# A change to a kernel

A Trainium2 kernel in Tile for eight cores. Each change is traced through the code before it is run; then its result is given, and at the end why.

## The inputs

From the reference program:

~~~python
kernel_name = 'mk_adaln_ffn_d2_seqx_r8_e472f6'
~~~

The reference program's inputs, by name, type and shape, before any split over the cores:

~~~text
x: bfloat16 [32, 128, 128]
cond_1024: bfloat16 [32, 128]
L0_cond_gate_w: bfloat16 [384, 4]
L0_cond_gate_b: bfloat16 [4]
L0_cond_time_w: bfloat16 [128, 8]
L0_cond_time_b: bfloat16 [8]
L0_cond_ew1: bfloat16 [4, 128, 512]
L0_cond_eb1: bfloat16 [4, 512]
L0_cond_ew2: bfloat16 [4, 512, 128]
L0_cond_eb2: bfloat16 [4, 128]
L0_cond_sw1: bfloat16 [128, 512]
L0_cond_sb1: bfloat16 [512]
L0_cond_sw2: bfloat16 [512, 128]
L0_cond_sb2: bfloat16 [128]
L0_ffn_w_router: bfloat16 [128, 8]
L0_ffn_w_gating: bfloat16 [128, 8]
L0_ffn_w_gate: bfloat16 [8, 128, 512]
L0_ffn_w_up: bfloat16 [8, 128, 512]
L0_ffn_w_down: bfloat16 [8, 512, 128]
L1_cond_W_router: bfloat16 [8, 256]
L1_cond_router_bias: bfloat16 [8]
L1_cond_s_w1: bfloat16 [2, 256, 128]
L1_cond_s_w3: bfloat16 [2, 256, 128]
L1_cond_s_w2: bfloat16 [2, 128, 256]
L1_cond_r_w1: bfloat16 [8, 128, 128]
L1_cond_r_w2: bfloat16 [8, 128, 128]
L1_ffn_U1: bfloat16 [128, 32]
L1_ffn_V1: bfloat16 [32, 512]
L1_ffn_b1: bfloat16 [512]
L1_ffn_U2: bfloat16 [512, 32]
L1_ffn_V2: bfloat16 [32, 128]
L1_ffn_b2: bfloat16 [128]
~~~

## The kernel

This version passes the check below.

~~~python
import numpy as np
import ml_dtypes
import concourse.bass as bass
from concourse import mybir
BF = mybir.dt.bfloat16
F32 = mybir.dt.float32
ACT = mybir.ActivationFunctionType
OP = mybir.AluOpType
AX = mybir.AxisListType
ET = mybir.EngineType
SHARD = ("core_a", "core_b", "hbm")
NB, L, D, F, E0, E1 = 4, 128, 128, 512, 4, 8
HD, WR = 42, 84
GROUPS = [(0, 2), (2, 1), (3, 1)]
def input_shard_spec():
    return {"x": (SHARD, None, None), "cond_1024": (SHARD, None)}
def kernel(tc, ins, outs):
    nc = tc.nc
    ins = {k: v[tuple(slice(None) for _ in v.shape)] for k, v in ins.items()}
    out = outs[0][:, :, :]
    V, S, PE, GP, SY = nc.vector, nc.scalar, nc.tensor, nc.gpsimd, nc.sync
    cst = np.zeros((128, 128 + 3), np.float32)
    cst[:, :128] = np.eye(128)
    cst[:HD, 128] = 1.0
    cst[HD:WR, 129] = 1.0
    cst[WR:, 130] = 1.0
    cst_d = nc.inline_tensor(cst.astype(ml_dtypes.bfloat16), name="ident_seg")
    with (
        tc.sbuf_pool(name="wp", bufs=1) as wp,
        tc.sbuf_pool(name="sp", bufs=2) as sp,
        tc.psum_pool(name="pm", bufs=5) as pm,
        tc.psum_pool(name="pa", bufs=2) as pa,
        tc.psum_pool(name="ps", bufs=1) as psm,
        tc.manual_schedule(engines={ET.PE, ET.Activation, ET.DVE, ET.SP, ET.Pool}),
        nc.allow_low_precision(reason="bf16 matmul operands"),
        nc.allow_non_contiguous_dma(reason="small rows"),
    ):
        def mm_tile(shape, dt=F32):
            return pm.tile(shape, dt, name="mm", tag="mm")
        def sm_tile(shape, dt=F32):
            return psm.tile(shape, dt, name="sm", tag="sm")
        def wt(shape, dt, name):
            return wp.tile(shape, dt, name=name)
        xt = wt([128, NB, D], BF, "xt")
        SY.dma_start(out=xt[:], in_=ins["x"].rearrange("b l d -> l b d"))
        cs = wt([128, 131], BF, "cs")
        S.dma_start(out=cs[:], in_=cst_d[:])
        ident, seg = cs[:, 0:128], cs[:, 128:131]
        wz = wt([128, 512], BF, "wz")
        V.memset(wz[:], 0.0)
        ones = wt([128, 128], F32, "ones")
        V.memset(ones[:], 1.0)
        warm = wt([128, 1], F32, "warm")
        S.activation(out=warm[:], in_=ones[:, 0:1], func=ACT.Gelu_apprx_tanh)
        bTb = wt([128, 5, 4], BF, "bTb")
        bT = wt([128, 5, 4], F32, "bT")
        colb = wt([128, 9], BF, "colb")
        condT = colb[:, 0:4]
        rows = wt([16, 128], BF, "rows")
        w1a = wt([128, 5, F], BF, "w1a")
        w2a = wt([128, 5, 4, D], BF, "w2a")
        w1 = {e: w1a[:, e, :] for e in range(5)}
        w2 = {e: w2a[:, e] for e in range(5)}
        def load_w1(e, n=1):
            if e == 4:
                SY.dma_start(out=w1a[:, 4, :], in_=ins["L0_cond_sw1"])
            else:
                SY.dma_start(out=w1a[:, e:e + n, :], in_=ins["L0_cond_ew1"][e:e + n].rearrange("e d f -> d e f"))
        def load_w2(e, n=1):
            if e == 4:
                SY.dma_start(out=w2a[:, 4], in_=ins["L0_cond_sw2"].rearrange("(p c) d -> p c d", c=4))
            else:
                SY.dma_start(out=w2a[:, e:e + n], in_=ins["L0_cond_ew2"][e:e + n].rearrange("e (p c) d -> p e c d", c=4))
        load_w1(4)
        SY.dma_start(out=bTb[:, 4, :], in_=ins["L0_cond_sb1"].rearrange("(p c) -> p c", c=4))
        SY.dma_start(out=colb[:, 0:4], in_=ins["cond_1024"].rearrange("b d -> d b"))
        load_w1(0)
        SY.dma_start(out=bTb[:, 0:4, :], in_=ins["L0_cond_eb1"].rearrange("e (p c) -> p e c", c=4))
        load_w2(4)
        load_w1(3)
        load_w1(1, 2)
        load_w2(0)
        load_w2(3)
        load_w2(1, 2)
        gw = wt([128, 3, 4], BF, "gw")
        GP.dma_start(out=gw[:], in_=ins["L0_cond_gate_w"].rearrange("(s d) e -> d s e", s=3))
        tw = wt([128, 8], BF, "tw")
        GP.dma_start(out=tw[:], in_=ins["L0_cond_time_w"])
        gtb = wt([128, 20], BF, "gtb")
        GP.dma_start(out=gtb[:, 0:4], in_=ins["L0_cond_gate_b"].partition_broadcast(128))
        GP.dma_start(out=gtb[:, 4:12], in_=ins["L0_cond_time_b"].partition_broadcast(128))
        GP.dma_start(out=colb[:, 4:8], in_=ins["L0_cond_eb2"].rearrange("b d -> d b"))
        GP.dma_start(out=colb[:, 8:9], in_=ins["L0_cond_sb2"].unsqueeze(1))
        wrg = wt([128, 2, 8], BF, "wrg")
        GP.dma_start(out=wrg[:, 0, :], in_=ins["L0_ffn_w_router"])
        GP.dma_start(out=wrg[:, 1, :], in_=ins["L0_ffn_w_gating"])
        GP.dma_start(out=rows[:], in_=ins["L1_cond_W_router"].rearrange("e (h d) -> (e h) d", h=2))
        GP.dma_start(out=gtb[:, 12:20], in_=ins["L1_cond_router_bias"].partition_broadcast(128))
        u1 = wt([128, 32], BF, "u1")
        GP.dma_start(out=u1[:], in_=ins["L1_ffn_U1"])
        u2 = wt([128, 4, 32], BF, "u2")
        GP.dma_start(out=u2[:], in_=ins["L1_ffn_U2"].rearrange("(p c) r -> p c r", c=4))
        v2 = wt([32, 128], BF, "v2")
        GP.dma_start(out=v2[:], in_=ins["L1_ffn_V2"])
        v1 = wt([128, F], BF, "v1")
        for j in range(4):
            GP.dma_start(out=v1[32 * j:32 * j + 32, :], in_=ins["L1_ffn_V1"])
        b2r = wt([128, 2, 128], BF, "b2r")
        V.memset(b2r[:], 0.0)
        for j in range(2):
            GP.dma_start(out=b2r[0:1, j, :], in_=ins["L1_ffn_b2"].unsqueeze(0))
        bz = wt([128, 128], BF, "bz")
        V.memset(bz[:], 0.0)
        pick = wt([128, 3, 512], BF, "pick")
        V.memset(pick[:, 0:2, :], 0.0)
        V.memset(pick[:, 2, :], 0.0)
        for c in range(4):
            V.memset(pick[32 * c:32 * c + 1, c // 2, 256 * (c % 2):256 * (c % 2) + 256], 1.0)
            V.memset(pick[32 * c:32 * c + 1, 2, 128 * c:128 * c + 128], 1.0)
            GP.dma_start(out=bz[32 * c:32 * c + 1, :], in_=ins["L1_ffn_b1"].rearrange("(p c) -> c p", c=4)[c:c + 1])
        wga = wt([128, E1, F], BF, "wga")
        wua = wt([128, E1, F], BF, "wua")
        wda = wt([128, E1, 4, D], BF, "wda")
        wg = [wga[:, e, :] for e in range(E1)]
        wu = [wua[:, e, :] for e in range(E1)]
        wd = [wda[:, e] for e in range(E1)]
        def load_g(e):
            SY.dma_start(out=wga[:, e:e + 2, :], in_=ins["L0_ffn_w_gate"][e:e + 2].rearrange("e d f -> d e f"))
        def load_u(e):
            SY.dma_start(out=wua[:, e:e + 2, :], in_=ins["L0_ffn_w_up"][e:e + 2].rearrange("e d f -> d e f"))
        def load_d(e):
            SY.dma_start(out=wda[:, e:e + 2], in_=ins["L0_ffn_w_down"][e:e + 2].rearrange("e (p c) d -> p e c d", c=4))
        rw1T = wt([128, 1, 8 * 128], BF, "rw1T")
        sw13T = [wt([128, 1, 512], BF, f"sw13T{i}") for i in range(2)]
        rw2 = wt([128, 8, 128], BF, "rw2")
        sw2 = wt([128, 2, 256], BF, "sw2")
        load_g(0)
        load_u(0)
        load_d(0)
        SY.dma_start_transpose(out=rw1T[:], in_=ins["L1_cond_r_w1"].rearrange("e f d -> (e f) d"))
        SY.dma_start_transpose(out=sw13T[0][:], in_=ins["L1_cond_s_w1"].rearrange("e f d -> (e f) d"))
        SY.dma_start_transpose(out=sw13T[1][:], in_=ins["L1_cond_s_w3"].rearrange("e f d -> (e f) d"))
        load_g(2)
        load_u(2)
        load_d(2)
        SY.dma_start(out=rw2[:], in_=ins["L1_cond_r_w2"].rearrange("e d f -> d e f"))
        SY.dma_start(out=sw2[:], in_=ins["L1_cond_s_w2"].rearrange("e d f -> d e f"))
        for e in (4, 6):
            load_g(e)
            load_u(e)
            load_d(e)
        def ch(w, c):
            return w.rearrange("d (p c) -> d c p", c=4)[:, c, :]
        def keep_warm(n, bank="mm"):
            p = pa.tile([128, 512], F32, name="acc", tag="acc") if bank == "acc" else (sm_tile if bank == "sm" else mm_tile)([128, 512])
            for _ in range(n):
                PE.matmul(p[:], lhsT=wz[:, 0:128], rhs=wz[:], start=True, stop=True, skip_group_check=True)
        keep_warm(4)
        xps = mm_tile([128, NB, 128], BF)
        for b in range(NB):
            PE.transpose(xps[:, b, :], xt[:, b, :], ident)
        xT = wt([128, NB, L], BF, "xT")
        V.tensor_copy(out=xT[:, 0:2, :], in_=xps[:, 0:2, :])
        S.activation(out=xT[:, 2:4, :], in_=xps[:, 2:4, :], func=ACT.Copy)
        agg = sm_tile([128, 3, NB])
        for b in range(NB):
            PE.matmul(agg[:, :, b], lhsT=xt[:, b, :], rhs=seg, start=True, stop=True, skip_group_check=True)
        V.tensor_copy(out=bT[:, 4, :], in_=bTb[:, 4, :])
        aggs = wt([128, 3, NB], F32, "aggs")
        V.tensor_copy(out=aggs[:], in_=agg[:])
        acc_c = [pa.tile([128, 2, L], F32, name="acc", tag="acc") for h in range(2)]
        hA = {e: wt([128, 4, NB, L], BF, f"hA{e}") for e in range(5)}
        def a_up(e, c):
            p = mm_tile([128, NB, L])
            PE.matmul(p[:], lhsT=ch(w1[e], c), rhs=xT[:], start=True, stop=True)
            S.activation(out=hA[e][:, c], in_=p[:], func=ACT.Gelu_apprx_tanh, bias=bT[:, e, c:c + 1])
        def a_up_half(e, h, c0):
            lo = HD if e == 2 else 0
            p = mm_tile([128, 2, 2, L - lo])
            for j in range(2):
                PE.matmul(p[:, j], lhsT=ch(w1[e], c0 + j), rhs=xT[:, 2 * h:2 * h + 2, lo:L], start=True, stop=True, skip_group_check=True)
            for j in range(2):
                S.activation(out=hA[e][:, c0 + j, 2 * h:2 * h + 2, lo:L], in_=p[:, j], func=ACT.Gelu_apprx_tanh, bias=bT[:, e, c0 + j:c0 + j + 1])
        def a_scale(e, bs, eng=V):
            for b in bs:
                eng.tensor_scalar(out=hA[e][:, :, b, :], in0=hA[e][:, :, b, :], scalar1=wbe[:, b, e:e + 1], scalar2=None, op0=OP.mult)
        def a_scale_chunk(e, h, c):
            hv = hA[e][:, c, 2 * h:2 * h + 2, HD:L]
            V.tensor_tensor(out=hv, in0=hv, in1=wbe[:, 2 * h:2 * h + 2, e:e + 1].to_broadcast([128, 2, L - HD]), op=OP.mult)
        def a_down(e, h, c):
            for lo, hi in {1: [(0, HD), (WR, L)], 2: [(HD, L)]}.get(e, [(0, L)]):
                PE.matmul(acc_c[h][:, :, lo:hi], lhsT=w2[e][:, c, :], rhs=hA[e][:, c, 2 * h:2 * h + 2, lo:hi], start=e == 4 and c == 0,
                          stop=e == 2 and c == 3, skip_group_check=True)
        def a_down2(e, c):
            a_down(e, 0, c)
            a_down(e, 1, c)
        th = wt([128, 4], F32, "th")
        S.activation(out=th[:], in_=condT, func=ACT.Tanh, scale=0.5)
        for c in range(2):
            a_up(4, c)
        for c in range(2, 4):
            a_up(4, c)
        V.tensor_copy(out=bT[:, 0:4, :], in_=bTb[:, 0:4, :])
        gws = wt([128, 3, 4], F32, "gws")
        V.tensor_scalar(out=gws[:, 0:2, :], in0=gw[:, 1:3, :], scalar1=1.0 / 86, scalar2=None, op0=OP.mult)
        V.tensor_tensor(out=gws[:, 2, :], in0=gws[:, 0, :], in1=gws[:, 1, :], op=OP.add)
        V.scalar_tensor_tensor(out=gws[:], in0=gw[:, 0, :].unsqueeze(1).to_broadcast([128, 3, 4]), scalar=1.0 / 128, in1=gws[:], op0=OP.mult, op1=OP.add)
        prod = wt([128, 80], F32, "prod")
        pg3 = wt([128, 3, 16], F32, "pg3")
        V.tensor_tensor(
            out=pg3.rearrange("p s (b e) -> p s b e", b=4),
            in0=aggs.unsqueeze(3).to_broadcast([128, 3, 4, 4]), in1=gws.unsqueeze(2).to_broadcast([128, 3, 4, 4]), op=OP.mult)
        sc = wt([128, 4], F32, "sc")
        V.scalar_tensor_tensor(out=sc[:], in0=th[:], scalar=1.0, in1=condT, op0=OP.add, op1=OP.mult)
        V.tensor_tensor(out=pg3[:, 0], in0=pg3[:, 0], in1=pg3[:, 1], op=OP.add)
        pm_ = wt([128, 4, 8], F32, "pm_")
        V.scalar_tensor_tensor(
            out=pm_[:], in0=sc.unsqueeze(2).to_broadcast([128, 4, 8]), scalar=0.5, in1=tw.unsqueeze(1).to_broadcast([128, 4, 8]), op0=OP.mult, op1=OP.mult)
        V.scalar_tensor_tensor(out=pg3[:, 2].rearrange("p (b e) -> p b e", e=4), in0=gtb[:, 0:4].unsqueeze(1).to_broadcast([128, 4, 4]), scalar=1.0 / 128,
                               in1=pg3[:, 2].rearrange("p (b e) -> p b e", e=4), op0=OP.mult, op1=OP.add)
        V.scalar_tensor_tensor(out=prod[:, 16:48].rearrange("p (b k) -> p b k", k=8), in0=gtb[:, 4:12].unsqueeze(1).to_broadcast([128, 4, 8]), scalar=1.0 / 128,
                               in1=pm_[:], op0=OP.mult, op1=OP.add)
        V.tensor_tensor(out=prod[:, 0:16], in0=pg3[:, 0], in1=pg3[:, 2], op=OP.add)
        a_up(0, 0)
        a_up(0, 1)
        a_down2(4, 0)
        lps = sm_tile([128, 48])
        PE.matmul(lps[:], lhsT=ones[:], rhs=prod[:, 0:48], start=True, stop=True)
        lg = wt([128, 48], F32, "lg")
        V.tensor_copy(out=lg[:], in_=lps[:])
        md = lg[:, 16:48].rearrange("p (b k) -> p b k", k=8)
        g4 = wt([128, 4, 4], F32, "g4")
        V.scalar_tensor_tensor(out=g4[:], in0=md[:, :, 0:4], scalar=1.0, in1=lg[:, 0:16].rearrange("p (b e) -> p b e", e=4), op0=OP.add, op1=OP.mult)
        V.tensor_tensor(out=g4[:], in0=g4[:], in1=md[:, :, 4:8], op=OP.add)
        a_up(0, 2)
        a_down2(4, 1)
        def exp_parts(shape, tag, power):
            t = sp.tile(shape, F32, name=tag + "t", tag=tag + "t")
            r = sp.tile(shape, F32, name=tag + "r", tag=tag + "r")
            def on_act(src):
                S.activation(out=t[:], in_=src, func=ACT.Tanh, scale=0.5 / power)
            def on_dve(dst):
                V.tensor_scalar(out=r[:], in0=t[:], scalar1=-1.0, scalar2=1.0, op0=OP.mult, op1=OP.add)
                V.reciprocal(out=r[:], in_=r[:])
                V.scalar_tensor_tensor(out=r[:], in0=t[:], scalar=1.0, in1=r[:], op0=OP.add, op1=OP.mult)
                k = power
                while k > 1:
                    V.tensor_tensor(out=dst if k == 2 else r[:], in0=r[:], in1=r[:], op=OP.mult)
                    k //= 2
            return on_act, on_dve
        S4 = [128, 4, 4]
        m1 = wt([128, 4], F32, "m1")
        V.tensor_reduce(out=m1[:], in_=g4[:], axis=AX.X, op=OP.max)
        gd = wt(S4, F32, "gd")
        V.tensor_tensor(out=gd[:], in0=g4[:], in1=m1.unsqueeze(2).to_broadcast(S4), op=OP.subtract)
        a_up(0, 3)
        a_down2(4, 2)
        a_up_half(3, 0, 0)
        ex_act, ex_dve = exp_parts(S4, "ge", 2)
        ex_act(gd[:])
        a_down2(4, 3)
        a_up_half(3, 0, 2)
        a_up_half(1, 0, 0)
        gq = wt(S4, F32, "gq")
        V.tensor_scalar(out=gq[:], in0=gd[:], scalar1=0.0, scalar2=-3.0e38, op0=OP.is_ge, op1=OP.mult)
        V.tensor_tensor(out=gq[:], in0=gq[:], in1=gd[:], op=OP.add)
        m2 = wt([128, 4], F32, "m2")
        V.tensor_reduce(out=m2[:], in_=gq[:], axis=AX.X, op=OP.max)
        sel = wt(S4, F32, "sel")
        V.tensor_tensor(out=sel[:], in0=gd[:], in1=m2.unsqueeze(2).to_broadcast(S4), op=OP.is_ge)
        ex = wt(S4, F32, "ex")
        ex_dve(ex[:])
        z = wt([128, 2, 4], F32, "z")
        V.tensor_tensor(out=sel[:], in0=sel[:], in1=ex[:], op=OP.mult)
        V.tensor_reduce(out=z[:, 0, :], in_=ex[:], axis=AX.X, op=OP.add)
        V.tensor_reduce(out=z[:, 1, :], in_=sel[:], axis=AX.X, op=OP.add)
        V.scalar_tensor_tensor(out=z[:, 0, :], in0=z[:, 0, :], scalar=1e-8, in1=z[:, 1, :], op0=OP.mult, op1=OP.add)
        V.reciprocal(out=z[:, 0, :], in_=z[:, 0, :])
        wbe = wt(S4, F32, "wbe")
        V.tensor_tensor(out=wbe[:], in0=sel[:], in1=z[:, 0, :].unsqueeze(2).to_broadcast(S4), op=OP.mult)
        eb2T, sb2T = colb[:, 4:8], colb[:, 8:9]
        pb = wt(S4, F32, "pb")
        GP.tensor_tensor(out=pb[:], in0=wbe[:], in1=eb2T.unsqueeze(1).to_broadcast(S4), op=OP.mult)
        cb = wt([128, 4, 3], F32, "cb")
        GP.tensor_tensor(out=cb[:, :, 0], in0=pb[:, :, 0], in1=pb[:, :, 3], op=OP.add)
        GP.tensor_tensor(out=cb[:, :, 0], in0=cb[:, :, 0], in1=sb2T.to_broadcast([128, 4]), op=OP.add)
        GP.tensor_tensor(out=cb[:, :, 1], in0=cb[:, :, 0], in1=pb[:, :, 2], op=OP.add)
        GP.tensor_tensor(out=cb[:, :, 0], in0=cb[:, :, 0], in1=pb[:, :, 1], op=OP.add)
        GP.tensor_tensor(out=cb[:, :, 2], in0=cb[:, :, 0], in1=pb[:, :, 2], op=OP.add)
        wrgf = wt([128, 16], F32, "wrgf")
        GP.tensor_copy(out=wrgf[:, 0:8], in_=wrg[:, 0, :])
        GP.tensor_scalar(out=wrgf[:, 8:16], in0=wrg[:, 1, :], scalar1=10.0, scalar2=None, op0=OP.mult)
        a_scale(0, range(4))
        keep_warm(2, "sm")
        a_up_half(1, 0, 2)
        a_scale(3, (0, 1))
        keep_warm(2, "sm")
        a_up_half(2, 0, 0)
        a_scale(1, (0, 1))
        a_up_half(2, 0, 2)
        a_up_half(3, 1, 0)
        a_up_half(3, 1, 2)
        for c in range(4):
            a_down2(0, c)
        for c in range(4):
            a_down(3, 0, c)
        a_up_half(1, 1, 0)
        for c in range(4):
            a_down(1, 0, c)
        a_up_half(1, 1, 2)
        for c in range(4):
            a_scale_chunk(2, 0, c)
            a_down(2, 0, c)
        ru = wt([128, 12, 32], BF, "ru")
        u2T = wt([32, 4, 128], BF, "u2T")
        uv = wt([128, 4, 128], BF, "uv")
        wrxf = wt([128, 8], F32, "wrxf")
        def prep_w():
            p = sm_tile([128, 16], BF)
            PE.transpose(p[:], rows[:], ident[0:16, 0:16])
            wrx = p.rearrange("p (e h) -> p h e", h=2)
            V.tensor_copy(out=wrxf[:], in_=wrx[:, 0, :])
            V.tensor_tensor(
                out=prod[:, 48:80].rearrange("p (b k) -> p b k", k=8),
                in0=condT.unsqueeze(2).to_broadcast([128, 4, 8]), in1=wrx[:, 1, :].unsqueeze(1).to_broadcast([128, 4, 8]), op=OP.mult)
        def prep_u():
            p = mm_tile([128, 12, 32])
            for e in range(8):
                PE.matmul(p[:, e, :], lhsT=rw2[:, e, :], rhs=u1[:], start=True, stop=True, skip_group_check=True)
            for e in range(4):
                PE.matmul(p[:, 8 + e, :], lhsT=sw2[:, e // 2, 128 * (e % 2):128 * (e % 2) + 128], rhs=u1[:], start=True, stop=True, skip_group_check=True)
            S.activation(out=ru[:, 0:8, :], in_=p[:, 0:8, :], func=ACT.Copy, scale=0.25)
            S.activation(out=ru[:, 8:12, :], in_=p[:, 8:12, :], func=ACT.Copy, scale=0.125)
        def prep_t():
            p = mm_tile([32, 4, 128], BF)
            for c in range(4):
                PE.transpose(p[:, c, :], u2[:, c, :], ident)
            S.activation(out=u2T[:], in_=p[:], func=ACT.Copy)
        def prep_v():
            p = mm_tile([128, 4, 128])
            for c in range(4):
                PE.matmul(p[:, c, :], lhsT=u2T[:, c, :], rhs=v2[:], start=True, stop=True, skip_group_check=True)
            S.activation(out=uv[:], in_=p[:], func=ACT.Copy)
        def rw1c(e):
            return rw1T[:, 0, 128 * e:128 * e + 128]
        def sw13c(i, k):
            return sw13T[i][:, 0, 128 * k:128 * k + 128]
        c32 = wt([128, NB, L], F32, "c32")
        cT = wt([128, NB, L], BF, "cT")
        cw = wt([128, NB, 8], BF, "cw")
        def b_entry(h):
            b0 = 2 * h
            bs = slice(b0, b0 + 2)
            f = lambda nm, sh: wt(sh, F32, f"{nm}{h}")
            m, d, t, r, e_ = f("em", [128, 4]), f("ed", [128, 4, 8]), f("et", [128, 4, 8]), f("er", [128, 4, 8]), f("ee", [128, 2, 2, 8])
            p_, z2, s_, q_ = f("ep", [128, 2, 8]), f("ez", [128, 2, 2]), f("es", [128, 2]), f("eq", [128, 2])
            ev_ = e_.rearrange("p b h e -> p (b h) e")
            st = {}
            def bias():
                a = acc_c[h]
                V.tensor_tensor(
                    out=c32[:, bs, 0:126].rearrange("p b (s l) -> p b s l", s=3),
                    in0=a[:, :, 0:126].rearrange("p b (s l) -> p b s l", s=3),
                    in1=cb[:, bs].unsqueeze(3).to_broadcast([128, 2, 3, 42]), op=OP.add)
                V.tensor_tensor(out=c32[:, bs, 126:128], in0=a[:, :, 126:128], in1=cb[:, bs, 2:3].to_broadcast([128, 2, 2]), op=OP.add)
            def logits():
                lp = st["lp"] = sm_tile([128, 4, 8])
                for b in range(2):
                    PE.matmul(lp[:, 2 * b:2 * b + 2, :], lhsT=c32[:, b0 + b, :], rhs=wrgf[:], start=True, stop=True, skip_group_check=True)
            yield bias
            yield logits
            yield lambda: V.tensor_copy(out=cT[:, bs], in_=c32[:, bs])
            yield lambda: V.tensor_reduce(out=m[:], in_=st["lp"][:], axis=AX.X, op=OP.max)
            yield lambda: V.tensor_tensor(out=d[:], in0=st["lp"][:], in1=m.unsqueeze(2).to_broadcast([128, 4, 8]), op=OP.subtract)
            yield lambda: S.activation(out=t[:], in_=d[:], func=ACT.Tanh, scale=0.25)
            yield lambda: V.tensor_scalar(out=r[:], in0=t[:], scalar1=-1.0, scalar2=1.0, op0=OP.mult, op1=OP.add)
            yield lambda: V.reciprocal(out=r[:], in_=r[:])
            yield lambda: V.scalar_tensor_tensor(out=r[:], in0=t[:], scalar=1.0, in1=r[:], op0=OP.add, op1=OP.mult)
            yield lambda: V.tensor_tensor(out=ev_, in0=r[:], in1=r[:], op=OP.mult)
            yield lambda: V.tensor_tensor(out=p_[:], in0=e_[:, :, 0, :], in1=e_[:, :, 1, :], op=OP.mult)
            yield lambda: V.tensor_reduce(out=z2[:], in_=e_[:], axis=AX.X, op=OP.add)
            yield lambda: V.tensor_reduce(out=s_[:], in_=p_[:], axis=AX.X, op=OP.add)
            yield lambda: V.scalar_tensor_tensor(out=q_[:], in0=z2[:, :, 0], scalar=1e-9, in1=z2[:, :, 1], op0=OP.mult, op1=OP.mult)
            yield lambda: V.tensor_tensor(out=s_[:], in0=s_[:], in1=q_[:], op=OP.add)
            yield lambda: V.reciprocal(out=s_[:], in_=s_[:])
            yield lambda: V.tensor_tensor(out=cw[:, bs], in0=p_[:], in1=s_.unsqueeze(2).to_broadcast([128, 2, 8]), op=OP.mult)
        entry0, entry1 = list(b_entry(0)), list(b_entry(1))
        entry0[0]()
        a_up_half(2, 1, 0)
        entry0[1]()
        a_scale(3, (2, 3), GP)
        entry0[2]()
        for fn in entry0[3:6]:
            fn()
        a_up_half(2, 1, 2)
        S.activation(out=warm[:], in_=ones[:, 0:1], func=ACT.Silu)
        a_scale(1, (2, 3), GP)
        sgs, hs, csc = {}, {}, {}
        def where(i):
            g = 0 if i < 16 else i // 8 - 1
            b0, nb = GROUPS[g]
            return (g, nb * L, i // 2, i % 2 * 2, 2) if g == 0 else (g, L, i % 8, 0, 4)
        def tokens(t, g):
            b0, nb = GROUPS[g]
            return t[:, b0:b0 + nb].rearrange("p b l -> p (b l)")
        def b_gate(i):
            g, n, e, c0, nc_ = where(i)
            p = mm_tile([128, nc_, n])
            for j in range(nc_):
                PE.matmul(p[:, j, :], lhsT=ch(wg[e], c0 + j), rhs=tokens(cT, g), start=True, stop=True, skip_group_check=True)
            sgs[i] = sp.tile([128, nc_, n], BF, name="sg", tag="sg", bufs=20)
            S.activation(out=sgs[i][:], in_=p[:], func=ACT.Silu)
        def b_bcast(k):
            g, n, e, _, _ = where(4 * k)
            b0, nb = GROUPS[g]
            ne = 512 // n
            p = mm_tile([128, ne, nb, L])
            for j in range(ne):
                for b in range(nb):
                    PE.matmul(p[:, j, b, :], lhsT=cw[:, b0 + b, e + j:e + j + 1].to_broadcast([128, 128]), rhs=ident, start=True, stop=True, skip_group_check=True)
            t = csc[k] = sp.tile([128, ne, n], BF, name="csc", tag="csc", bufs=3)
            V.tensor_tensor(out=t[:], in0=p.rearrange("p e b l -> p e (b l)"), in1=tokens(cT, g).unsqueeze(1).to_broadcast([128, ne, n]), op=OP.mult)
        cwd, cwb = {}, {}
        def b_spread(h, e0):
            d = cwd[h] = nc.dram_tensor(f"cwd{h}", [2, 8, L], BF, kind="Internal")
            SY.dma_start(out=d[:, :, :].rearrange("b e l -> l (b e)"), in_=cw[:, 2 * h:2 * h + 2, :].rearrange("p b e -> p (b e)"))
            t = cwb[h] = wt([128, 2, 8 - e0, L], BF, f"cwb{h}")
            for b in range(2):
                SY.dma_start(out=t[:, b], in_=d[b, e0:8, :].rearrange("e l -> (e l)").partition_broadcast(128))
        def b_scaled(k):
            g, n, e, _, _ = where(4 * k)
            b0, nb = GROUPS[g]
            ne = 512 // n
            t = csc[k] = sp.tile([128, ne, n], BF, name="csc", tag="csc", bufs=3)
            if g == 0:
                for b in range(2):
                    GP.tensor_tensor(out=t[:, :, b * L:(b + 1) * L], in0=cwb[0][:, b, e - 4:e - 2, :], in1=cT[:, b, :].unsqueeze(1).to_broadcast([128, 2, L]), op=OP.mult)
            else:
                e = 4 * (k % 2)
                GP.tensor_tensor(out=t[:], in0=cwb[1][:, b0 - 2, e:e + 4, :], in1=cT[:, b0, :].unsqueeze(1).to_broadcast([128, 4, L]), op=OP.mult)
        def b_up(i, via_act=False):
            g, n, e, c0, nc_ = where(i)
            p = mm_tile([128, nc_, n])
            for j in range(nc_):
                PE.matmul(p[:, j, :], lhsT=ch(wu[e], c0 + j), rhs=csc[i // 4][:, e % (512 // n), :], start=True, stop=True, skip_group_check=True)
            hs[i] = sp.tile([128, nc_, n], BF, name="hB", tag="hB", bufs=4)
            if via_act:
                t = sp.tile([128, nc_, n], BF, name="usb", tag="usb")
                S.activation(out=t[:], in_=p[:], func=ACT.Copy)
                V.tensor_tensor(out=hs[i][:], in0=t[:], in1=sgs[i][:], op=OP.mult)
            else:
                V.tensor_tensor(out=hs[i][:], in0=p[:], in1=sgs[i][:], op=OP.mult)
        accs = {}
        def b_down(i):
            g, n, e, c0, nc_ = where(i)
            if e == 0 and c0 == 0:
                accs[g] = pa.tile([128, n], F32, name="acc", tag="acc")
            for j in range(nc_):
                PE.matmul(accs[g][:], lhsT=wd[e][:, c0 + j, :], rhs=hs[i][:, j, :], start=e == 0 and c0 + j == 0, stop=e == 7 and c0 + j == 3)
        x1, x1b, hr, gates, gdt, gds, PT, hD = {}, {}, {}, {}, {}, {}, {}, {}
        def c_x1(g):
            N = GROUPS[g][1] * L
            xv = tokens(xT, g)
            x1[g] = wt([128, N], F32, f"x1{g}")
            V.tensor_tensor(out=x1[g][:], in0=accs[g][:], in1=xv, op=OP.add)
            x1b[g] = wt([128, N], BF, f"x1b{g}")
            V.tensor_copy(out=x1b[g][:], in_=x1[g][:])
            hr[g] = wt([128, 16, N], BF, f"hr{g}")
        def c_route(g):
            b0, nb = GROUPS[g]
            shp = [128, nb, 8]
            f = lambda nm, sh=shp: wt(sh, F32, f"{nm}{g}")
            t, u, q, s, se, mx, mk = f("rt"), f("ruu"), f("rqq"), f("rss"), f("rse"), f("rmx"), f("rmk")
            dn, hh, aa = f("rdn", [128, nb]), f("rhh", [128, nb]), f("raa", [128, nb])
            st = {}
            s12 = wt([128, nb, 12], F32, f"rsx{g}")
            GP.memset(s12[:, :, 8:12], 1.0)
            gates[g] = s12
            def cond_part():
                lp = st["lp"] = sm_tile([128, nb, 8])
                PE.matmul(lp.rearrange("p b e -> p (b e)"), lhsT=ones[:], rhs=prod[:, 48 + 8 * b0:48 + 8 * (b0 + nb)], start=True, stop=False, skip_group_check=True)
            def logits():
                lp = st["lp"]
                for b in range(nb):
                    PE.matmul(lp[:, b, :], lhsT=x1[g][:, b * L:(b + 1) * L], rhs=wrxf[:], start=False, stop=True, skip_group_check=True)
            yield cond_part
            yield logits
            def tanh():
                S.activation(out=t[:], in_=st["lp"][:], func=ACT.Tanh, scale=0.25)
                S.activation(out=u[:], in_=t[:], func=ACT.Square, bias=1.0)
            yield tanh
            yield lambda: V.tensor_tensor(out=q[:], in0=t[:], in1=t[:], op=OP.mult)
            yield lambda: V.tensor_scalar(out=q[:], in0=q[:], scalar1=2.0, scalar2=2.0, op0=OP.mult, op1=OP.add)
            yield lambda: V.reciprocal(out=q[:], in_=q[:])
            yield lambda: V.tensor_tensor(out=s[:], in0=u[:], in1=q[:], op=OP.mult)
            yield lambda: V.tensor_tensor(out=se[:], in0=s[:], in1=gtb[:, 12:20].unsqueeze(1).to_broadcast(shp), op=OP.add)
            for b in range(nb):
                yield lambda b=b: V.max(out=mx[:, b, :], in_=se[:, b, :])
            for b in range(nb):
                yield lambda b=b: V.scalar_tensor_tensor(out=mk[:, b, :], in0=se[:, b, :], scalar=mx[:, b, 1:2], in1=s[:, b, :], op0=OP.is_ge, op1=OP.mult,
                                                         accum_out=dn[:, b:b + 1])
            yield lambda: V.tensor_scalar(out=hh[:], in0=dn[:], scalar1=1e-9, scalar2=1e30, op0=OP.is_le, op1=OP.mult)
            yield lambda: V.tensor_tensor(out=q[:], in0=se[:], in1=mx[:, :, 1:2].to_broadcast(shp), op=OP.is_ge)
            yield lambda: V.scalar_tensor_tensor(out=aa[:], in0=dn[:], scalar=1e-9, in1=hh[:], op0=OP.add, op1=OP.add)
            yield lambda: V.scalar_tensor_tensor(out=q[:], in0=q[:], scalar=0.5e-30, in1=hh.unsqueeze(2).to_broadcast(shp), op0=OP.mult, op1=OP.mult)
            yield lambda: V.reciprocal(out=aa[:], in_=aa[:])
            for b in range(nb):
                yield lambda b=b: V.scalar_tensor_tensor(out=s12[:, b, 0:8], in0=mk[:, b, :], scalar=aa[:, b:b + 1], in1=q[:, b, :], op0=OP.mult, op1=OP.add)
        def c_shared(g, i, silu):
            n = GROUPS[g][1] * L
            k = 512 // n
            a, b = mm_tile([128, k, n]), mm_tile([128, k, n])
            for m_, p in ((0, a), (1, b)):
                for j in range(k):
                    PE.matmul(p[:, j, :], lhsT=sw13c(m_, k * i + j), rhs=x1b[g][:], start=True, stop=True, skip_group_check=True)
            t = sp.tile([128, k, n], BF, name="cth", tag="cth")
            o = hr[g][:, 8 + k * i:8 + k * i + k, :]
            if silu:
                S.activation(out=t[:], in_=a[:], func=ACT.Silu)
                V.tensor_tensor(out=o, in0=b[:], in1=t[:], op=OP.mult)
            else:
                S.activation(out=t[:], in_=a[:], func=ACT.Tanh, scale=0.5)
                u = sp.tile([128, k, n], BF, name="cus", tag="cus")
                S.activation(out=u[:], in_=a[:], func=ACT.Copy, scale=0.5)
                v = sp.tile([128, k, n], BF, name="cvs", tag="cvs")
                S.activation(out=v[:], in_=b[:], func=ACT.Copy)
                def products(eng):
                    eng.tensor_tensor(out=o, in0=v[:], in1=u[:], op=OP.mult)
                    eng.tensor_tensor(out=hr[g][:, 12 + k * i:12 + k * i + k, :], in0=o, in1=t[:], op=OP.mult)
                if g == 1:
                    products(GP)
                return products
        def c_routed(g, i):
            n = GROUPS[g][1] * L
            k = 512 // n
            p = mm_tile([128, k, n])
            for j in range(k):
                PE.matmul(p[:, j, :], lhsT=rw1c(k * i + j), rhs=x1b[g][:], start=True, stop=True, skip_group_check=True)
            S.activation(out=hr[g][:, k * i:k * i + k, :], in_=p[:], func=ACT.Gelu)
        def c_down(g, b):
            p = mm_tile([128, 12, 32])
            for k in range(12):
                two = g > 0 and k >= 8
                PE.matmul(p[:, k, :], lhsT=hr[g][:, k, b * L:(b + 1) * L], rhs=ru[:, k, :], start=True, stop=not two, skip_group_check=True)
                if two:
                    PE.matmul(p[:, k, :], lhsT=hr[g][:, k + 4, b * L:(b + 1) * L], rhs=ru[:, k, :], start=False, stop=True, skip_group_check=True)
            if g == 0:
                t = gdt[g, b] = wt([128, 8, 32], BF, f"gdt{g}{b}")
                V.tensor_tensor(out=t[:], in0=p[:, 0:8, :], in1=gates[g][:, b, 0:8].unsqueeze(2).to_broadcast([128, 8, 32]), op=OP.mult)
                u = gds[b] = wt([128, 4, 32], BF, f"gds{b}")
                S.activation(out=u[:], in_=p[:, 8:12, :], func=ACT.Copy)
            else:
                t = gdt[g, b] = wt([128, 12, 32], BF, f"gdt{g}{b}")
                V.tensor_tensor(out=t[:], in0=p[:], in1=gates[g][:, b, :].unsqueeze(2).to_broadcast([128, 12, 32]), op=OP.mult)
        def c_turn(g):
            b0, nb = GROUPS[g]
            p = mm_tile([128, nb * L]) if g == 0 else pa.tile([128, nb * L], F32, name="acc", tag="acc")
            for b in range(nb):
                for q in range(3):
                    PE.matmul(p[:, b * L:(b + 1) * L], lhsT=(gds[b] if g == 0 and q == 2 else gdt[g, b][:, 4 * q:4 * q + 4, :]).rearrange("p e r -> p (e r)"), rhs=ident,
                              start=q == 0, stop=q == 2, skip_group_check=True)
            PT[g] = wt([128, nb * L], BF, f"PT{g}")
            if g == 0:
                S.activation(out=PT[g][:], in_=p[:], func=ACT.Copy)
            else:
                V.tensor_copy(out=PT[g][:], in_=p[:])
        zp = {}
        def d_bias(g):
            n = GROUPS[g][1] * L
            for k in range(n // 128):
                zp[g, k] = (sm_tile if g == 2 else mm_tile)([128, 512 // n, n])
                PE.matmul(zp[g, k].rearrange("p c n -> p (c n)"), lhsT=bz[:], rhs=pick[:, k if n == 256 else 2, :], start=True, stop=False, skip_group_check=True)
        def d_hidden(g):
            n = GROUPS[g][1] * L
            m = 512 // n
            hD[g] = wt([128, 4, n], BF, f"hD{g}")
            for k in range(n // 128):
                p = zp[g, k]
                for j in range(m):
                    PE.matmul(p[:, j, :], lhsT=ch(v1, m * k + j), rhs=PT[g][:], start=False, stop=j == m - 1, skip_group_check=True)
                S.activation(out=hD[g][:, m * k:m * k + m, :], in_=p[:], func=ACT.Gelu_apprx_tanh)
        o = {}
        op_ = {}
        two = lambda a, j: a.rearrange("p (t j) -> p j t", j=2)[:, j, :]
        def d_start(g, pool=None):
            m = GROUPS[g][1] * L // 2
            p = op_[g] = mm_tile([m, 2, 128])
            PE.matmul(p.rearrange("p j d -> p (j d)"), lhsT=pick[:, 0, 0:m], rhs=b2r.rearrange("p j d -> p (j d)"), start=True, stop=False, skip_group_check=True)
            for j in range(2):
                PE.matmul(p[:, j, :], lhsT=two(x1b[g], j), rhs=ident, start=False, stop=False, skip_group_check=True)
        def d_out(g):
            m = GROUPS[g][1] * L // 2
            p = op_[g]
            step = 2 if g == 0 else 4
            for c0 in range(0, 4, step):
                for j in range(2):
                    for c in range(c0, c0 + step):
                        PE.matmul(p[:, j, :], lhsT=two(hD[g][:, c, :], j), rhs=uv[:, c, :], start=False, stop=c == 3, skip_group_check=True)
            o[g] = wt([m, 2, 128], BF, f"o{g}")
            if g == 1:
                S.activation(out=o[g][:], in_=p[:], func=ACT.Copy)
            else:
                V.tensor_copy(out=o[g][:], in_=p[:])
        side = {}
        def at(i, *fs):
            side.setdefault(i, []).extend(fs)
        for i, f in enumerate((prep_u, prep_t, prep_v, prep_w)):
            at(3 + i, f)
        at(0, entry1[1])
        at(1, *entry1[3:6])
        for i in range(5):
            at(2 + i, *entry1[6 + 2 * i:8 + 2 * i])
        at(7, entry1[16], lambda: b_spread(1, 0))
        at(18, lambda: c_x1(0))
        route0 = list(c_route(0))
        at(18, route0[0])
        at(20, *route0[1:3])
        at(20, lambda: c_shared(0, 0, True))
        at(21, lambda: c_shared(0, 1, True))
        for i in range(8):
            at(21 + i, *route0[3 + 2 * i:5 + 2 * i])
        for i in range(4):
            at(23 + i, lambda i=i: c_routed(0, i))
        at(26, lambda: c_x1(1))
        route1 = list(c_route(1))
        at(28, *route1[0:3])
        at(28, lambda: c_shared(1, 0, False))
        at(29, lambda: c_routed(1, 0), lambda: c_routed(1, 1))
        for i in range(3):
            at(29 + i, *route1[3 + 3 * i:6 + 3 * i])
        at(30, lambda: c_down(0, 0), lambda: c_down(0, 1))
        for c in range(4):
            a_down(3, 1, c)
        b_gate(0)
        b_gate(1)
        b_gate(2)
        for fn in entry0[6:]:
            fn()
        for c in range(4):
            a_down(1, 1, c)
        b_spread(0, 4)
        b_gate(3)
        b_bcast(0)
        b_gate(4)
        for c in range(4):
            a_scale_chunk(2, 1, c)
            a_down(2, 1, c)
        b_gate(5)
        entry1[0]()
        entry1[2]()
        gates_out = 6
        for i in range(32):
            while gates_out < min(32, 6 + (5 * (i + 1)) // 4):
                b_gate(gates_out)
                gates_out += 1
            if i % 4 == 1 and i // 4 + 2 < 8:
                b_scaled(i // 4 + 2)
            if i == 1:
                b_bcast(1)
            b_up(i)
            if i >= 2:
                b_down(i - 2)
            for fn in side.get(i, []):
                fn()
        b_down(30)
        route2 = list(c_route(2))
        route2[0]()
        c_turn(0)
        b_down(31)
        c_x1(2)
        for fn in route2[1:3]:
            fn()
        products = c_shared(2, 0, False)
        c_routed(2, 0)
        c_routed(2, 1)
        S.activation(out=warm[:], in_=ones[:, 0:1], func=ACT.Gelu_apprx_tanh)
        rest1, rest2 = route1[12:], route2[3:]
        for i in range(max(len(rest1), len(rest2))):
            for r in (rest1, rest2):
                if i < len(r):
                    r[i]()
            if i == 8:
                products(V)
                c_down(1, 0)
        d_bias(0)
        d_hidden(0)
        keep_warm(2, "acc")
        c_down(2, 0)
        d_bias(1)
        d_bias(2)
        d_start(0)
        c_turn(1)
        c_turn(2)
        d_hidden(1)
        d_hidden(2)
        d_start(1)
        d_out(0)
        d_out(1)
        d_start(2)
        d_out(2)
        ev = [wt([nb * L // 2, 8, 2 * 128], BF, f"ev{g}") for g, (b0, nb) in enumerate(GROUPS)]
        ng = range(len(GROUPS))
        with tc.collective(replica_groups=[list(range(8))], shared_outs=[ev[g][:] for g in ng], sems=len(GROUPS)) as cc:
            inc = [cc.remote_dma_broadcast_einops(ev[g][:], o[g].rearrange("p j d -> p (j d)"), remote_sem=cc.sems[g], repeat="R p f -> S p R f") for g in ng]
            for g in ng:
                cc.wait_inc(cc.sems[g], inc[g], acquire=[ev[g][:]])
        ov = out.rearrange("(r b) l d -> r (b l) d", b=NB)
        for g, (b0, nb) in enumerate(GROUPS):
            SY.dma_start(out=ov[:, b0 * L:(b0 + nb) * L, :].rearrange("r (p j) d -> p r (j d)", j=2), in_=ev[g][:])
~~~

## The check

Each version is built for the chip and then run in the instruction-level simulator with its race detector on. The run must end, and the outputs must be finite and agree with the reference within bounds. A version can fail by a data race, a semaphore race, a deadlock, NaN or inf, wrong values, a read of memory that it has not written, or a refusal by the build. The simulator fills memory that was never written with NaN and refuses most reads of bytes that still belong to an earlier tile. Tile gives a tile its slot at its first write; tiles of one tag take their slots in the order in which the code first writes them, while other ready work may be reordered; a deadlock over slots is found when the kernel is built. The race detector takes semaphore waits and drains, with what follows from them, as order. Queue order serves between TensorE's matmuls and transposes, except in the row-tile case below; on another engine it does not order a compute instruction's write after an earlier compute instruction's read, whatever the distance. It also counts as data races, when nothing orders them, two engines on one PSUM bank and 32-partition quadrant, reads included; two matmuls from different row tiles of one tiling mode into one bank and quadrant; and two Pool instructions in which different Q7 cores both read or both write the same 16 partitions, the cores being counted from each operand's start partition. A wait on an engine's compute instruction covers its earlier compute instructions. Most reads of SBUF or PSUM bytes last written under another tensor's name are refused, padding included.

## Change 1, to the kernel above

~~~diff
--- before.py
+++ after.py
@@ -107,8 +107,6 @@
             GP.dma_start(out=v1[32 * j:32 * j + 32, :], in_=ins["L1_ffn_V1"])
         b2r = wt([128, 2, 128], BF, "b2r")
         V.memset(b2r[:], 0.0)
-        for j in range(2):
-            GP.dma_start(out=b2r[0:1, j, :], in_=ins["L1_ffn_b2"].unsqueeze(0))
         bz = wt([128, 128], BF, "bz")
         V.memset(bz[:], 0.0)
         pick = wt([128, 3, 512], BF, "pick")
@@ -117,7 +115,6 @@
         for c in range(4):
             V.memset(pick[32 * c:32 * c + 1, c // 2, 256 * (c % 2):256 * (c % 2) + 256], 1.0)
             V.memset(pick[32 * c:32 * c + 1, 2, 128 * c:128 * c + 128], 1.0)
-            GP.dma_start(out=bz[32 * c:32 * c + 1, :], in_=ins["L1_ffn_b1"].rearrange("(p c) -> c p", c=4)[c:c + 1])
         wga = wt([128, E1, F], BF, "wga")
         wua = wt([128, E1, F], BF, "wua")
         wda = wt([128, E1, 4, D], BF, "wda")
@@ -155,7 +152,7 @@
             p = pa.tile([128, 512], F32, name="acc", tag="acc") if bank == "acc" else (sm_tile if bank == "sm" else mm_tile)([128, 512])
             for _ in range(n):
                 PE.matmul(p[:], lhsT=wz[:, 0:128], rhs=wz[:], start=True, stop=True, skip_group_check=True)
-        keep_warm(4)
+        keep_warm(7)
         xps = mm_tile([128, NB, 128], BF)
         for b in range(NB):
             PE.transpose(xps[:, b, :], xt[:, b, :], ident)
@@ -166,6 +163,8 @@
         for b in range(NB):
             PE.matmul(agg[:, :, b], lhsT=xt[:, b, :], rhs=seg, start=True, stop=True, skip_group_check=True)
         V.tensor_copy(out=bT[:, 4, :], in_=bTb[:, 4, :])
+        bR = wt([128, 128], BF, "bR")
+        V.memset(bR[:], 0.0)
         aggs = wt([128, 3, NB], F32, "aggs")
         V.tensor_copy(out=aggs[:], in_=agg[:])
         acc_c = [pa.tile([128, 2, L], F32, name="acc", tag="acc") for h in range(2)]
@@ -177,8 +176,16 @@
         def a_up_half(e, h, c0):
             lo = HD if e == 2 else 0
             p = mm_tile([128, 2, 2, L - lo])
+            by_row = h == 0
+            if by_row:
+                k = 4 * e + c0
+                PE.matmul(p.rearrange("p j b l -> p j (b l)"), lhsT=bR[:], rhs=ident[:, k:k + 2].unsqueeze(2).to_broadcast([128, 2, 2 * (L - lo)]),
+                          start=True, stop=False, skip_group_check=True)
             for j in range(2):
-                PE.matmul(p[:, j], lhsT=ch(w1[e], c0 + j), rhs=xT[:, 2 * h:2 * h + 2, lo:L], start=True, stop=True, skip_group_check=True)
+                PE.matmul(p[:, j], lhsT=ch(w1[e], c0 + j), rhs=xT[:, 2 * h:2 * h + 2, lo:L], start=not by_row, stop=True, skip_group_check=True)
+            if by_row:
+                S.activation(out=hA[e][:, c0:c0 + 2, 2 * h:2 * h + 2, lo:L], in_=p[:], func=ACT.Gelu_apprx_tanh)
+                return
             for j in range(2):
                 S.activation(out=hA[e][:, c0 + j, 2 * h:2 * h + 2, lo:L], in_=p[:, j], func=ACT.Gelu_apprx_tanh, bias=bT[:, e, c0 + j:c0 + j + 1])
         def a_scale(e, bs, eng=V):
@@ -201,6 +208,9 @@
         for c in range(2, 4):
             a_up(4, c)
         V.tensor_copy(out=bT[:, 0:4, :], in_=bTb[:, 0:4, :])
+        bps = sm_tile([20, 128], BF)
+        PE.transpose(bps[:], bTb.rearrange("p e c -> p (e c)"), ident)
+        V.tensor_copy(out=bR[0:20, :], in_=bps[:])
         gws = wt([128, 3, 4], F32, "gws")
         V.tensor_scalar(out=gws[:, 0:2, :], in0=gw[:, 1:3, :], scalar1=1.0 / 86, scalar2=None, op0=OP.mult)
         V.tensor_tensor(out=gws[:, 2, :], in0=gws[:, 0, :], in1=gws[:, 1, :], op=OP.add)
@@ -222,10 +232,10 @@
                                in1=pm_[:], op0=OP.mult, op1=OP.add)
         V.tensor_tensor(out=prod[:, 0:16], in0=pg3[:, 0], in1=pg3[:, 2], op=OP.add)
         a_up(0, 0)
+        lps = sm_tile([128, 48])
+        PE.matmul(lps[:], lhsT=ones[:], rhs=prod[:, 0:48], start=True, stop=True)
         a_up(0, 1)
         a_down2(4, 0)
-        lps = sm_tile([128, 48])
-        PE.matmul(lps[:], lhsT=ones[:], rhs=prod[:, 0:48], start=True, stop=True)
         lg = wt([128, 48], F32, "lg")
         V.tensor_copy(out=lg[:], in_=lps[:])
         md = lg[:, 16:48].rearrange("p (b k) -> p b k", k=8)
@@ -253,11 +263,11 @@
         V.tensor_reduce(out=m1[:], in_=g4[:], axis=AX.X, op=OP.max)
         gd = wt(S4, F32, "gd")
         V.tensor_tensor(out=gd[:], in0=g4[:], in1=m1.unsqueeze(2).to_broadcast(S4), op=OP.subtract)
+        ex_act, ex_dve = exp_parts(S4, "ge", 2)
+        ex_act(gd[:])
         a_up(0, 3)
         a_down2(4, 2)
         a_up_half(3, 0, 0)
-        ex_act, ex_dve = exp_parts(S4, "ge", 2)
-        ex_act(gd[:])
         a_down2(4, 3)
         a_up_half(3, 0, 2)
         a_up_half(1, 0, 0)
@@ -290,7 +300,11 @@
         wrgf = wt([128, 16], F32, "wrgf")
         GP.tensor_copy(out=wrgf[:, 0:8], in_=wrg[:, 0, :])
         GP.tensor_scalar(out=wrgf[:, 8:16], in0=wrg[:, 1, :], scalar1=10.0, scalar2=None, op0=OP.mult)
-        a_scale(0, range(4))
+        for j in range(2):
+            GP.dma_start(out=b2r[0:1, j, :], in_=ins["L1_ffn_b2"].unsqueeze(0))
+        for c in range(4):
+            GP.dma_start(out=bz[32 * c:32 * c + 1, :], in_=ins["L1_ffn_b1"].rearrange("(p c) -> c p", c=4)[c:c + 1])
+        a_scale(0, (0, 1))
         keep_warm(2, "sm")
         a_up_half(1, 0, 2)
         a_scale(3, (0, 1))
@@ -300,17 +314,15 @@
         a_up_half(2, 0, 2)
         a_up_half(3, 1, 0)
         a_up_half(3, 1, 2)
-        for c in range(4):
-            a_down2(0, c)
-        for c in range(4):
-            a_down(3, 0, c)
         a_up_half(1, 1, 0)
-        for c in range(4):
-            a_down(1, 0, c)
-        a_up_half(1, 1, 2)
+        for e in (0, 3, 1):
+            for c in range(4):
+                a_down(e, 0, c)
         for c in range(4):
             a_scale_chunk(2, 0, c)
             a_down(2, 0, c)
+        a_up_half(1, 1, 2)
+        a_up_half(2, 1, 0)
         ru = wt([128, 12, 32], BF, "ru")
         u2T = wt([32, 4, 128], BF, "u2T")
         uv = wt([128, 4, 128], BF, "uv")
@@ -386,15 +398,15 @@
             yield lambda: V.tensor_tensor(out=cw[:, bs], in0=p_[:], in1=s_.unsqueeze(2).to_broadcast([128, 2, 8]), op=OP.mult)
         entry0, entry1 = list(b_entry(0)), list(b_entry(1))
         entry0[0]()
-        a_up_half(2, 1, 0)
         entry0[1]()
-        a_scale(3, (2, 3), GP)
         entry0[2]()
+        a_scale(0, (2, 3))
+        for c in range(4):
+            a_down(0, 1, c)
         for fn in entry0[3:6]:
             fn()
         a_up_half(2, 1, 2)
         S.activation(out=warm[:], in_=ones[:, 0:1], func=ACT.Silu)
-        a_scale(1, (2, 3), GP)
         sgs, hs, csc = {}, {}, {}
         def where(i):
             g = 0 if i < 16 else i // 8 - 1
@@ -605,12 +617,17 @@
         def at(i, *fs):
             side.setdefault(i, []).extend(fs)
         for i, f in enumerate((prep_u, prep_t, prep_v, prep_w)):
-            at(3 + i, f)
-        at(0, entry1[1])
-        at(1, *entry1[3:6])
+            at(8 + i, f)
+        at(0, lambda: a_scale(3, (2, 3)), *[lambda c=c: a_down(3, 1, c) for c in range(4)])
+        at(1, lambda: a_scale(1, (2, 3)), *[lambda c=c: a_down(1, 1, c) for c in range(4)])
+        for c in range(4):
+            at(2 + c // 2, lambda c=c: a_scale_chunk(2, 1, c), lambda c=c: a_down(2, 1, c))
+        at(4, entry1[0], entry1[2])
+        at(5, entry1[1])
+        at(6, *entry1[3:6])
         for i in range(5):
-            at(2 + i, *entry1[6 + 2 * i:8 + 2 * i])
-        at(7, entry1[16], lambda: b_spread(1, 0))
+            at(6 + i, *entry1[6 + 2 * i:8 + 2 * i])
+        at(10, entry1[16], lambda: b_spread(1, 0))
         at(18, lambda: c_x1(0))
         route0 = list(c_route(0))
         at(18, route0[0])
@@ -629,31 +646,21 @@
         for i in range(3):
             at(29 + i, *route1[3 + 3 * i:6 + 3 * i])
         at(30, lambda: c_down(0, 0), lambda: c_down(0, 1))
-        for c in range(4):
-            a_down(3, 1, c)
         b_gate(0)
         b_gate(1)
         b_gate(2)
         for fn in entry0[6:]:
             fn()
-        for c in range(4):
-            a_down(1, 1, c)
         b_spread(0, 4)
         b_gate(3)
         b_bcast(0)
         b_gate(4)
-        for c in range(4):
-            a_scale_chunk(2, 1, c)
-            a_down(2, 1, c)
-        b_gate(5)
-        entry1[0]()
-        entry1[2]()
-        gates_out = 6
+        gates_out = 5
         for i in range(32):
             while gates_out < min(32, 6 + (5 * (i + 1)) // 4):
                 b_gate(gates_out)
                 gates_out += 1
-            if i % 4 == 1 and i // 4 + 2 < 8:
+            if i % 4 == 1 and i < 8 or i % 4 == 3 and 8 < i < 24:
                 b_scaled(i // 4 + 2)
             if i == 1:
                 b_bcast(1)
~~~

### Trace

1. The hunks, in order.
 - b2r and bz: the six Pool DMAs are cut from the start of the queue.
 - `keep_warm(7)`: three more matmuls into one "mm" tile.
 - New SBUF tile `bR` [128,128] bf16, with a memset.
 - `a_up_half`: for h==0, one bias matmul and one merged activation.
 - New "sm" tile `bps` [20,128] and a copy into `bR[0:20]`.
 - `lps` goes ahead of `a_up(0, 1)`.
 - `ex_act` goes ahead of `a_up(0, 3)`.
 - b2r and bz DMAs are re-added after `wrgf`; `a_scale(0)` covers batches 0 and 1 only.
 - The a_down order is rebuilt per half.
 - After entry0[2], `a_scale(0, (2, 3))` and `a_down(0, 1, c)`.
 - Half-1 work of experts 3, 1, 2, and entry1, go into `side`; preps move to 8..11.
 - `gates_out = 5`, and a new `b_scaled` schedule.

2. Moved DMAs. `V.memset(b2r[:], 0.0)` and `V.memset(bz[:], 0.0)` still come first in program order, so the row loads overwrite zeros. The readers, `d_bias` and `d_start`, come after the expert loop. Tile tracks the write over the memset and the read after the DMA. This closes.

3. `bR` contents. Who writes what the bias matmul reads? The memset covers all 128 rows. The copy covers rows 0..19 from `bps`. `PE.transpose(bps[:], bTb.rearrange("p e c -> p (e c)"), ident)` reads all 20 columns: `bTb[:, 4, :]` and `bTb[:, 0:4, :]` are both loaded earlier by SY. The output is bf16 like its input, which the Trainium skill's PSUM page requires of a transpose. 128 unit-step elements make whole 4-byte words, so the pairing described there loses nothing. Row 4e+c, column p holds `bTb[p, e, c]`.

4. Bias matmul values. `ident[:, k:k+2]` with k = 4e+c0 picks rows k and k+1, so out[m, j, n] = bTb[m, e, c0+j]. First trip e=3, c0=0: k=12, rows 12 and 13. For e=3, c0=2: rows 14 and 15, both below 20. For e=2: k=8 or 10, and the broadcast is [128,2,172], matching `p` viewed as [128,2,(2·86)]. Sizes are 512 and 344 fp32, within one bank.

5. Do the flags destroy the bias? The first matmul has `start=True` over the entire tile. The Trainium skill's PSUM page says the first flag clears the bank's bits and overwrites, and later matmuls without it add where the bit is set. All columns of `p` have their bit set by the bias matmul. Both j matmuls use `start=not by_row`, that is False, so j=1 does not clear anything either. For h=1 the flag stays True with a per-j bias, as before. The merged activation has shape [128,2,2,L-lo] on both sides, three free dims, with no bias operand needed. The bf16 bias times 1.0 is exact in fp32.

6. "sm" has one slot. The sequence is agg (read by the aggs copy), bps (read by the `bR` copy), lps (read by the lg copy), then the keep_warm tiles. Each reader is issued before the next tile's first write. Could lps block PE in a cycle? It waits for `prod[:, 0:48]` on DVE, whose inputs are aggs, gws, th and loaded data. The DVE's preceding `bR` copy waits only for the transpose, earlier on PE. `ex_act` on ACT waits for `gd`, which hangs on lg and lps; neither needs `a_up(0, 3)`. No cycle.

7. First half. acc_c[h] opens in `a_down2(4, 0)` and receives all of expert 4 before `for e in (0, 3, 1)`. Batches 0,1 of experts 0, 3, 1 are scaled before these loops. Expert 2 is scaled chunk by chunk, each before its `a_down(2, 0, c)`. entry0[0] then reads a complete acc_c[0]. Its logits use wrgf, written earlier on Pool.

8. Second half. Is each half of each expert scaled exactly once, before use? Expert 0: `a_scale(0, (2, 3))` then `a_down(0, 1, c)`. Expert 3 in side 0, expert 1 in side 1, each scale first in the list. Expert 2: c=0,1 at trip 2, c=2,3 at trip 3, scale then down. All `a_up_half(e, 1, ...)` are issued before the loop: (3,0),(3,2),(1,0),(1,2),(2,0),(2,2). The lambdas bind `c=c`. Then entry1[0] at trip 4 reads a complete acc_c[1].

9. "acc" has two slots, and accs[0] is first written at trip 2 by `b_down(0)`, while acc_c[1] is still accumulating until trip 3. Does it take acc_c[1]'s bank? acc_c[0] has its last reader at entry0[0], so its slot is the free one. accs[1] starts at trip 18, after entry1[0] at trip 4. The banks differ, so interleaved groups do not clear each other's bits.

10. entry1 has 17 members, 0..16. Trip 4 runs 0 and 2, trip 5 runs 1, trip 6 runs 3..5 then 6,7, trip 7 8,9, trip 8 10,11, trip 9 12,13, trip 10 14,15 and then 16 with the spread. Order holds. `cT` half 1 is written at trip 4; its first gate is index 16, issued when 6+5(i+1)//4 reaches 17, at i=8. Good.

11. `b_scaled`: i=1,5 give k=2,3; i=11,15,19,23 give k=4,5,6,7. All six appear once. `cwb[1]` exists from trip 10, before i=11. csc[4] is needed at b_up(16), csc[7] at b_up(28). Slots: at i=11, csc[1] has been finished since b_up(7), while csc[2] ends with b_up(11) and csc[3] is live. Even if slot rotation chose csc[2], b_up(11) needs nothing from Pool after that point, so the wait ends.

12. Gates: five before the loop; trip 0 goes to 7, so indices 5 and 6. None is skipped, and sgs[i] exists before b_up(i). At most about 12 are outstanding against 20 slots. hB: hs[4] reuses hs[0], read by b_down(0) at trip 2.

13. Preps at 8..11: prep_v at 10 follows prep_t at 9. prep_w's "sm" tile at 11 follows entry1's lp, read at trip 6; the next is route0 at 18. `wrxf` and `prod[:, 48:80]` are written at 11, before use from 18. `ru` is read at 30.

14. Queue cycles with side work: at trip 2 PE's `a_down(2, 1, 0)` waits for a DVE scale placed after hs[2], whose matmul and Silu are already issued. At trip 6 ACT's Tanh waits for DVE, which waits for logits issued on PE at trip 5. Each points backwards in program order, so no deadlock. The scales moved from Pool to DVE operate in place on SBUF with legal shapes; `bR` adds 256 bytes per partition.

15. The riskiest new access is the h==0 accumulation onto the bias in PSUM, closed by `start=not by_row` after a full-tile `start=True`. Next is the acc bank reuse at trip 2, closed by entry0[0] having released acc_c[0]. No fault was found on any path traced; the forecast is a pass.

Verdict before the run: it passes the check (chance of passing: 90 in 100).

### Result

The version passed the check.

## Why change 1 passed

A near version deadlocked:

~~~text
concourse.bass_interp.DeadlockException: Deadlock detected!
Tile sm_709 (needed by I-710, InstMatmult from kernel.py::332) is waiting for a slot of tag 'sm' (without tag= or offset=, a tile's tag is its name) of pool 'ps' (bufs=1); all of that tag's slots are held by sm_694.
If the tiles on a line above must be live at the same time, raise bufs= for their tag or give some of them another tag.
Core 0, ins I-711, InstTensorCopy from kernel.py::334 deadlocked waiting for instruction I-710, InstMatmult from kernel.py::332 to complete in instruction I-711
[cut]
~~~

From that version to this one:

~~~diff
--- before.py
+++ after.py
@@ -618,5 +618,5 @@
             side.setdefault(i, []).extend(fs)
         for i, f in enumerate((prep_u, prep_t, prep_v, prep_w)):
-            at(3 + i, f)
+            at(8 + i, f)
         at(0, lambda: a_scale(3, (2, 3)), *[lambda c=c: a_down(3, 1, c) for c in range(4)])
         at(1, lambda: a_scale(1, (2, 3)), *[lambda c=c: a_down(1, 1, c) for c in range(4)])
~~~

The tag "sm" has one slot (`tc.psum_pool(name="ps", bufs=1)`), and each engine's queue keeps the order written. The easiest place to break was `prep_w`, which writes a new "sm" tile with a PE transpose and then runs `V.tensor_copy(out=wrxf[:], in_=wrx[:, 0, :])`. `entry1[1]` at trip 5 writes the logits tile into that slot; its readers `entry1[3]` and `entry1[4]` run on DVE at trip 6.

With `at(3 + i, f)`, `prep_w` lands on trip 6. The prep loop registers first, so it runs before `entry1[3:6]`. The transpose then waits for the slot, DVE waits at the copy for the transpose, and the readers that would free the slot queue behind that copy. The message fits: sm_709, needed by I-710 (InstMatmult), waits while sm_694 holds the slot, and I-711 (InstTensorCopy) waits for I-710. The message does not say which code made sm_694, but tiles of one tag are first written in code order, and the "sm" tile written just before `prep_w`'s is the logits tile of `entry1[1]`.

`at(8 + i, f)` puts `prep_w` on trip 11, after the readers at trip 6 and before route0 at trip 18. Before the change, `at(3 + i, f)` was safe because `at(0, entry1[1])` and `at(1, *entry1[3:6])` finished with the slot by trip 1. The rule comes from the code and the message: readers of a tile in a one-slot tag must be issued before the next tile's dependents on the same queue.

On a chip. No chip run of this version is shown, and a pass in the simulator leaves that open.

The trace in hindsight. The forecast was right. Step 13 decided it: the logits tile is read at trip 6, `prep_w` writes at trip 11 and route0 at trip 18. Step 10 supports it with the entry1 order, and step 14 with the general backwards-wait argument. The last step ranked the bias accumulation and the acc bank reuse as riskiest, while the near version broke on the single "sm" slot. Recounted: 17 entry1 members, gate 16 first issued at i=8, `b_scaled` for k=2..7, and at most 12 outstanding gates against 20 slots all hold. The pass settles the slot-cycle doubts of steps 6, 9, 11 and 14 as far as the build goes.

To carry over. When work that uses a tag with one slot is moved between loop trips, list the tag's tiles in issue order, including the registration order within one trip. Check that every reader of the held tile is queued before any instruction on the same engine that depends on the next tile.
